# A change to a kernel

A Trainium2 kernel in raw Bass. Each change is traced through the code before it is run; then its result is given, and at the end why.

## The inputs

From the reference program:

~~~python
kernel_name = 'mk_gnn_resnorm_d2_gnn_r8_443f5c'
~~~

The reference program's inputs, by name, type and shape:

~~~text
x: float32 [12500, 128]
src: int32 [200000]
dst: int32 [200000]
edge_attr_16: float32 [200000, 16]
edge_type_9: int32 [200000]
L0_gnn_W_msg: float32 [128, 128]
L0_gnn_b_msg: float32 [128]
L0_gnn_edge_embed: float32 [9, 128]
L0_gnn_W_ih: float32 [384, 128]
L0_gnn_W_hh: float32 [384, 128]
L0_gnn_b_ih: float32 [384]
L0_gnn_b_hh: float32 [384]
L1_gnn_enc_w0: float32 [16, 128]
L1_gnn_enc_b0: float32 [128]
L1_gnn_w1_0: float32 [128, 256]
L1_gnn_b1_0: float32 [256]
L1_gnn_g0: float32 [256]
L1_gnn_be0: float32 [256]
L1_gnn_rm0: float32 [256]
L1_gnn_rv0: float32 [256]
L1_gnn_w2_0: float32 [256, 128]
L1_gnn_b2_0: float32 [128]
L1_gnn_enc_w: float32 [2, 16, 128]
L1_gnn_enc_b: float32 [2, 128]
L1_gnn_w1: float32 [2, 256, 256]
L1_gnn_b1: float32 [2, 256]
L1_gnn_g: float32 [2, 256]
L1_gnn_be: float32 [2, 256]
L1_gnn_rm: float32 [2, 256]
L1_gnn_rv: float32 [2, 256]
L1_gnn_w2: float32 [2, 256, 128]
L1_gnn_b2: float32 [2, 128]
~~~

## The kernel

This version passes the check below. Parts that the changes do not touch are left out, as marked.

~~~python
import concourse.bass as bass
from concourse import mybir
from concourse.alu_op_type import AluOpType as ALU
from contextlib import ExitStack
F32 = mybir.dt.float32
BF16 = mybir.dt.bfloat16
F16 = mybir.dt.float16
I32 = mybir.dt.int32
ACT = mybir.ActivationFunctionType
X = mybir.AxisListType.X
P = 128
N = 12500
NB = 98
# ... lines 14 to 16 left out
C = 1563
RW = 20
# ... lines 19 to 21 left out
GT = 4
GB = 7
NGR = NB // GB
J = 13
# ... lines 26 to 29 left out
K = 9
LT = 3
LR = 10
NS = NB * K
# ... lines 34 to 36 left out
SG = 25
BD = 4 * J
# ... lines 39 to 43 left out
QL = NS // LT
SQ = 4 * K // LT
KQ = K // LT
XC = 3 * P + 51
# ... lines 48 to 54 left out
NTP = 1664
NTF = 1624
W0 = 64
NBIN = NB + 1
# ... lines 59 to 68 left out
        self.sem, self.total = sem, 0
    def inc(self, n=1):
        self.total += n
        return self.sem, n
class Later:
    def __init__(self, s, more=0):
        self.sem, self.base = s.sem, (s.base if isinstance(s, Later) else s.total) + more
# ... lines 76 to 86 left out
    got, g0 = [], 0
# ... lines 88 to 95 left out
HU = 13
# ... lines 97 to 112 left out
        self.at = 4 * (u % HU)
# ... lines 114 to 116 left out
    got, c = [], 0
# ... lines 118 to 133 left out
    at, m, work = [], 0, 0
# ... lines 135 to 155 left out
    got = [by_counts.pop(0)]
# ... lines 157 to 175 left out
        at = 0 if x.u == 0 else QS0 if x.u == JX else 16 * x.u + 2
# ... lines 177 to 185 left out
SLOTS = first_schedule()
# ... lines 187 to 190 left out
    return sum(1 if x.dense else 2 for x, _ in NODE[:n + 1])
# ... lines 192 to 200 left out
        self.k, self.lay, pos = k, k // SG, k % SG
# ... lines 202 to 205 left out
        self.block0 = NB * self.lay + sum(4 if v < SG - 1 else 2 for v in ORDER[:pos])
        self.group0 = KQ * self.block0
GRP = [Group(k) for k in range(3 * SG)]
def group_of(r):
    return next(x for x in GRP if x.group0 <= r < x.group0 + x.groups)
# ... lines 211 to 221 left out
        self.sem, self.n = sem, 0
# ... lines 223 to 230 left out
        self.hot = sem(f"sort{d}_onehots")
# ... lines 232 to 239 left out
        self.got = [Later(r, 16 * passes * slot_rows(i)) for i, r in enumerate(rows)]
        self.hot = sem(f"{name}_onehots")
        self.mm = sem(f"{name}_sums")
        self.add = sem(f"{name}_added")
    def set(self, tiles, width, table, idx, rel, rows, small, types):
        self.tiles, self.width, self.table, self.idx, self.rel, self.rows = tiles, width, table, idx, rel, rows
# ... lines 246 to 257 left out
def general(nc, ctx, kept, used, gathers, x, dst, src, typ, ea, wmsgT, wihT, whhT, emb, bmsg, bih, bhh, encT, w1a, w1b, w2, pv, out):
    WM, WI, WH, EC, W1A, W1B, W2, MM, EB, PV, SCL, IOTA, DIF, TRI, IDN, ONE, V17, EP, ZER, FL, FW = kept.tensors
    PS = kept.banks
    spare = [Later(s) for s in used]
    def sb(name, shape, dt=F32):
        return ctx.enter_context(nc.sbuf_tensor(name, shape, dt))
    def new(name):
# ... lines 265 to 294 left out
        at = [0]
# ... lines 296 to 310 left out
    OH = [dw(248).bitcast(BF16)[:, 0:W5 * NBIN].rearrange("p (c b) -> p c b", b=NBIN) for _ in range(4)]
# ... lines 312 to 330 left out
    RELA = xr2(NTP // 2).bitcast(BF16)
# ... lines 332 to 336 left out
    XB = [dr(P) for _ in range(4)]
    XMT = [dr(2 * P) for _ in range(2)]
    RZ = [dr(2 * P) for _ in range(2)]
    TN = [dr(P) for _ in range(2)]
    DD = [dr(2 * P) for _ in range(2)]
# ... lines 342 to 387 left out
    n_in = sem("n_in")
    tanh_done = sem("tanh_done")
    xb_free = sem("xb_free")
    y_done = sem("y_done")
# ... lines 392 to 431 left out
        at = {}
# ... lines 433 to 515 left out
        for _ in range(NBIN):
# ... lines 517 to 553 left out
    def agg_vector(v, A, ready, after):
        base, top = A.table
        width = A.width
        def adds(q):
# ... lines 558 to 563 left out
            for j in range(n):
# ... lines 565 to 567 left out
                if A.small:
                    at, k, _ = A.small
# ... lines 570 to 632 left out
    def part1_vector(v):
# ... lines 634 to 692 left out
        for gr in range(NGR):
            yb, sts = Y[gr % 2], ST[gr % 2]
            for bi in range(GB):
                b = gr * GB + bi
                sl, s2 = b % 4, b % 2
                gb = PS[6 + s2]
# ... lines 699 to 727 left out
        for got in work:
# ... lines 729 to 775 left out
    def part2_vector(v):
        st = Count(step2)
        for lay in range(3):
# ... lines 779 to 782 left out
            def dense(k, step):
# ... lines 784 to 808 left out
                if step == 5 and fin:
# ... lines 810 to 812 left out
                    for j in range(nb):
                        v.tensor_scalar(y[:, j, :], y[:, j, :], stt[:, j, 6:7], stt[:, j, 7:8], ALU.subtract,
                                        ALU.mult).then_inc(fin_done.sem, 1)
# ... lines 816 to 827 left out
    def part1_scalar(s):
        s.wait_ge(scat_b.sem, scat_b.base + 16 * C)
        s.copy(BIG[32:41, NX:2 * NX], ZER[32:41, 0:1].broadcast_to([9, NX])).then_inc(cleared2.sem, 1)
        s.wait_ge(setup.sem, setup.base + SETUP_V17)
        s.copy(T17, V17[0:17, 2:3].broadcast_to([17, NP])).then_inc(cleared2.sem, 1)
# ... lines 833 to 836 left out
        def records(k):
# ... lines 838 to 841 left out
            s.copy(RECA[i][:, 0:u, 2:18], EAR[i][:, 0:u, :]).then_inc(rec_made.sem, 1)
            s.copy(RECA[i][:, 0:u, 0].bitcast(I32), DSTi[:, c0:c0 + u]).then_inc(rec_made.sem, 1)
            s.copy(RECA[i][:, 0:u, 1], RELS[:, c0:c0 + u]).then_inc(rec_made.sem, 1)
        records(0)
        made = 1
        for gr in range(NGR):
            sts = ST[gr % 2]
            for bi in range(GB):
                b = gr * GB + bi
                s2 = b % 2
                gb = PS[6 + s2]
# ... lines 853 to 855 left out
                s.copy(XMT[s2], PS[2 + s2][:, 0:2 * P]).then_inc(xmt_done.sem, 1)
                s.wait_ge(gates_done.sem, gates_done.base + b + 1)
                if b >= 2:
                    s.wait_ge(y_done.sem, y_done.base + b - 1)
                s.activation(RZ[s2], gb[:, 0:256], ACT.Sigmoid).then_inc(rz_done.sem, 1)
                s.wait_ge(n_in.sem, n_in.base + b + 1)
                s.activation(TN[s2], DD[s2][:, 0:P], ACT.Tanh).then_inc(tanh_done.sem, 1)
# ... lines 863 to 867 left out
            for bi in range(GB):
                b = gr * GB + bi
                s.wait_ge(x1t_done.sem, x1t_done.base + b + 1)
                s.copy(AGG[:, b * P:(b + 1) * P], PS[bi % 2][:, 0:P]).then_inc(agg_set.sem, 1)
# ... lines 872 to 876 left out
    def general_scalar(s):
        s.wait_ge(setup.sem, setup.base + SETUP_ZER)
        s.copy(AGG, ZER[:, 0:1].broadcast_to([P, NX])).then_inc(cleared.sem, 1)
        s.copy(BIG[32:41, NX:2 * NX], ZER[32:41, 0:1].broadcast_to([9, NX])).then_inc(cleared.sem, 1)
# ... lines 881 to 887 left out
    def part2_scalar(s):
        for lay in range(3):
# ... lines 890 to 893 left out
            def chunk(i):
                s.wait_ge(ra_in[i % 3].sem, ra_in[i % 3].base + 16 * (i // 3 + 1))
                s.copy(IDXA[:, RC * i:RC * (i + 1)], RAR[i % 3][:, :, 0].bitcast(I32)).then_inc(ra_made.sem, 1)
                s.copy(RELA[:, RC * i:RC * (i + 1)], RAR[i % 3][:, :, 1]).then_inc(ra_made.sem, 1)
# ... lines 898 to 926 left out
    def part1_tensor(t):
# ... lines 928 to 945 left out
        for gr in range(NGR):
            yb = Y[gr % 2]
            for bi in range(GB):
# ... lines 949 to 951 left out
                t4, gb = PS[2 + s2], PS[6 + s2]
# ... lines 953 to 959 left out
                if b >= 2:
                    t.wait_ge(y_done.sem, y_done.base + b - 1)
# ... lines 962 to 964 left out
                t.matmul(gb[:, 384:512], XMT[s2][:, 0:P], WH[:, 256:384], start=False, stop=True).then_inc(gates_done.sem, 1)
# ... lines 966 to 974 left out
        for got in work:
# ... lines 976 to 988 left out
        for lay in range(3):
# ... lines 990 to 1047 left out
        for lay in range(3):
# ... lines 1049 to 1056 left out
    def general_gpsimd(g):
        g.iota(IOTA[:], [[1, P]], base=0, channel_multiplier=0, allow_small_or_imprecise_dtypes=True).then_inc(iotas.sem, 1)
# ... lines 1059 to 1073 left out
    def part1_sync(y):
# ... lines 1075 to 1094 left out
        for gr in range(NGR):
            for bi in range(GB):
                b = gr * GB + bi
                if b >= 4:
                    y.wait_ge(xb_free.sem, xb_free.base + b - 3)
                y.dma_start(XB[b % 4], xv[b]).then_inc(xb_in[b % 4].sem, 16)
# ... lines 1101 to 1113 left out
        for lay in range(3):
# ... lines 1115 to 1159 left out
    def general_sync(y):
        for to, frm in ((DSTi, dst), (SRCi, src), (TYPi, typ)):
            y.dma_start(to, frm).then_inc(idx_in.sem, 16)
        for to, frm in ((WM[:], wmsgT), (WI[:], wihT), (WH[:], whhT), (EC[:], encT),
# ... lines 1164 to 1166 left out
                        (EB[32:41, 0, :], emb), (EB[32:41, 1, :], bmsg.broadcast_to([9, P])),
# ... lines 1168 to 1177 left out
def program(nc, x, dst, src, typ, ea, wmsgT, wihT, whhT, emb, bmsg, bih, bhh, encT, w1a, w1b, w2, pv, out):
    ctx = ExitStack()
    with ctx:
        def sb(name, shape, dt=F32, into=ctx):
            return into.enter_context(nc.sbuf_tensor(name, shape, dt))
# ... lines 1183 to 1187 left out
        Md = nc.dram_tensor("counts", (SG * P, BD * 512), BF16).ap()
        HDd = [nc.dram_tensor(f"h{i}_dense", (P * BD, 3 * P), BF16).ap() for i in range(3)]
        HGd = [nc.dram_tensor(f"h{i}_gathered", (NP - P * BD, 3 * P), BF16).ap() for i in range(3)]
# ... lines 1191 to 1200 left out
        WM = sb("WM", [P, P])
        WI = sb("WI", [P, 384])
        WH = sb("WH", [P, 384])
        EC = sb("EC", [P, 51])
# ... lines 1205 to 1207 left out
        MM = sb("MM", [51, 3, 256])
        EB = sb("EB", [96, 2, P])
        PV = sb("PV", [P, 33])
        SCL = sb("SCL", [P, 3, 4])
        IOTA = sb("IOTA", [P, P])
        DIF = sb("DIF", [P, P])
        TRI = sb("TRI", [P, P])
        IDN = sb("IDN", [P, P])
        ONE = sb("ONE", [P, P])
        V17 = sb("V17", [51, 4])
        EP = sb("EP", [P, 1])
        ZER = sb("ZER", [P, 1])
# ... lines 1220 to 1225 stand in the diff
        RELA = sb("RELA", [P, NS], F32, quick)
        ECT = sb("ECT", [51, P], F32, quick)
        front = ExitStack()
# ... lines 1229 to 1235 stand in the diff
        WMI = sb("WMI", [P, 384], F32, front)
        EBI = sb("EBI", [16, 512], F32, front)
        PADX = sb("PADX", [P, 3 * P], BF16, front)
        EBT = sb("EBT", [P, 16], F32, front)
        WMT = sb("WMT", [P, P], F32, front)
        IO256 = sb("IO256", [P, 256], F16, front)
# ... lines 1242 to 1248 stand in the diff
        PC = sb("PC", [P, 2, 4, 3, P], BF16, front)
        RT = sb("RT", [P, 4, P], F32, front)
        XT = sb("XT", [P, 2, 512], F32, front)
        MT = sb("MT", [P, 3, 2048], BF16, front)
        XPS = sb("XPS", [P, 3, 4, 3, P], BF16, front)
        CAR = sb("CAR", [P, 2, NB], F16, front)
        SELH = sb("SELH", [P, P], F16, front)
        IOTM = sb("IOTM", [P, NB], F16, front)
        I512 = sb("I512", [P, 512], F16, front)
        TRIH = sb("TRIH", [P, P], F16, front)
        ONEH = sb("ONEH", [P, P], F16, front)
        BRR = sb("BRR", [1, 512], F32, front)
        front.close()
# ... lines 1262 to 1264 left out
        BRI = DD[0:1, :, :].rearrange("p a b -> p (a b)")[:, 0:512]
        BRH = RZ[0:1, :, :].rearrange("p a b -> p (a b)")[:, 0:512]
# ... lines 1267 to 1273 left out
        big = carve(BIG2)
        mst0 = big(4 * 1024)
        B16 = big(CP // 2).bitcast(F16)
        DJ = big(CP // 2).bitcast(F16)
        RELS = big(CP // 2).bitcast(F16)
# ... lines 1279 to 1285 stand in the diff
        OH = [big(GT * NB // 2).bitcast(F16).rearrange("p (c b) -> p c b", b=NB) for _ in range(3)]
        PRD = [big(GT * NB).rearrange("p (c b) -> p c b", b=NB) for _ in range(2)]
        EAR = [big(64 * 16).rearrange("p (c w) -> p c w", w=16) for _ in range(2)]
        RECA = [big(64 * RW).rearrange("p (c w) -> p c w", w=RW) for _ in range(3)]
        recs0 = big(2 * 2 * 4 * HU * RW)
        RECS = [recs0[:, 8 * HU * RW * i:8 * HU * RW * (i + 1)].rearrange("p (j c w) -> p j c w", j=2, w=RW) for i in range(2)]
        DSF = [big(8 * HU).rearrange("p (j c) -> p j c", j=2) for _ in range(2)]
        OHS = [big(GT * 64).bitcast(BF16).rearrange("p (c b) -> p c b", b=P) for _ in range(3)]
        OHD = [big(256).bitcast(BF16) for _ in range(8)]
# ... lines 1295 to 1306 left out
        HP = sb("HP", [P, BD, 3, P], BF16, layers)
        MS = sb("MS", [P, MR, 4, MB, P], BF16, layers)
        GL = sb("GL", [P, LR, LT, 448], BF16, layers)
        SL = sb("SL", [P, LR, LT, P], BF16, layers)
# ... lines 1311 to 1319 left out
        RECL = sb("RECL", [P, 2, BD + 4 * K, RW], F32, layers)
        EAP = sb("EAP", [P, 2, BD + 4 * K, 3, 17], BF16, layers)
        ER = sb("ER", [P, BD + 4 * K, 17], F32, layers)
        OHL = sb("OHL", [P, 2, J, P], BF16, layers)
        CNT = sb("CNTQ", [51, SG + 1], F32, layers)
        layers.close()
        rec_l = RECL[:, :, :, :].rearrange("p a c w -> p (a c w)")
# ... lines 1327 to 1335 left out
        hot = sem("rank_onehots")
# ... lines 1337 to 1344 left out
        ohs = sem("cell_src")
# ... lines 1346 to 1357 left out
        q0_hot = sem("q0_onehots")
# ... lines 1359 to 1374 left out
        n_in = sem("n_in")
        tanh_done = sem("tanh_done")
        xb_free = sem("xb_free")
        y_done = sem("y_done")
# ... lines 1379 to 1393 left out
        row_hot = sem("row_onehots")
        row_sum = sem("row_sums")
        row_attr = sem("row_attrs")
# ... lines 1397 to 1404 left out
        ea3 = sem("ea_low")
        ohl = sem("attr_onehots")
# ... lines 1407 to 1433 left out
        def setup_vector(v):
            def own(instr):
                instr.then_inc(*dve.inc())
# ... lines 1437 to 1439 left out
            v.memset(NULA[:, :, 0:1].bitcast(I32), 512 * J).then_inc(*consts.inc())
            own(v.memset(PADX[:], 0.0))
            v.memset(ONE[:], 1.0).then_inc(*consts.inc())
            v.memset(EP[:], EPS).then_inc(*consts.inc())
            v.memset(ZER[:], 0.0).then_inc(*consts.inc())
            v.memset(ONEH[:], 1.0).then_inc(*consts.inc())
            v.wait_ge(iotas.sem, 6)
            v.tensor_scalar(TRIH[:], DIF[:], 0.0, None, ALU.is_ge).then_inc(*consts.inc())
# ... lines 1448 to 1453 stand in the diff
            own(v.tensor_scalar(TMPI, SRCi[:], 7, None, ALU.logical_shift_right))
            v.wait_ge(dve.sem, dve.total)
            own(v.tensor_copy(B16[:, 0:C], TMPI))
            v.wait_ge(dve.sem, dve.total)
            own(v.tensor_scalar(TMPI, DSTi[:], 9, None, ALU.logical_shift_right))
            v.wait_ge(dve.sem, dve.total)
            own(v.tensor_copy(DJ[:, 0:C], TMPI))
            v.wait_ge(dve.sem, dve.total)
            own(v.tensor_scalar(TMPI, SRCi[:], 127, None, ALU.bitwise_and))
            v.wait_ge(dve.sem, dve.total)
            v.tensor_copy(RELS[:, 0:C], TMPI).then_inc(*consts.inc())
            v.tensor_scalar(V17[:, 0:1], DIF[0:51, 0:1], 0.0, None, ALU.is_equal).then_inc(*consts.inc())
            v.tensor_scalar(V17[:, 1:2], DIF[0:51, 0:1], -16.0, None, ALU.is_equal).then_inc(*consts.inc())
            v.wait_ge(consts.sem, CONST_ALL)
            own(v.tensor_tensor(V17[:, 2:3], V17[:, 0:1], V17[:, 1:2], ALU.add))
        def order_vector(v):
            v.tensor_scalar(TYPF[:], TYPi, 0.0, 8.0, ALU.max, ALU.min).then_inc(*dve.inc())
            v.tensor_tensor(DREL[:], DSTi[:], N0B[:, 8:8 + C], ALU.subtract).then_inc(*flags.inc())
        def x_rest(v, i):
# ... lines 1473 to 1476 left out
            v.tensor_tensor(RT[:, 0:n, :], Y[:, i % 2, 0:n, :], PC[:, i % 2, 0:n, 0, :], ALU.subtract).then_inc(*rest1.inc())
        def x_low(v, i):
            v.wait_ge(part2.sem, i + 1)
            n = 4 if i < SG - 1 else 2
            v.tensor_tensor(PC[:, i % 2, 0:n, 2, :], RT[:, 0:n, :], PC[:, i % 2, 0:n, 1, :], ALU.subtract).then_inc(*part3.inc())
        def window_keys(v, w):
            mk, key, sl = MK[w.q % 2][:, 0:w.n], KEY[w.q % 2][:, 0:w.n], slice(w.lo, w.hi)
            if w.dense:
                v.tensor_scalar(mk, DJ[:, sl], float(w.q), None, ALU.is_equal).then_inc(*dve.inc())
            else:
                v.tensor_scalar(mk, DJ[:, sl], float(J), None, ALU.is_ge).then_inc(*dve.inc())
                v.wait_ge(dve.sem, dve.total)
                v.scalar_tensor_tensor(mk, B16[:, sl], float(NB), mk, ALU.is_lt, ALU.mult).then_inc(*dve.inc())
            v.wait_ge(dve.sem, dve.total)
            v.scalar_tensor_tensor(key, mk, -200.0, B16[:, sl], ALU.mult, ALU.add).then_inc(*dve.inc())
            v.wait_ge(dve.sem, dve.total)
        def window_places(v, w):
# ... lines 1494 to 1497 left out
            v.scalar_tensor_tensor(mk, r, float(128 if w.dense else 128 * K), mk, ALU.is_le, ALU.mult).then_inc(*dve.inc())
            ri, lo, hi = (i[:, 0:w.n] for i in RI)
            v.scalar_tensor_tensor(t1, b, float(SKEW), r, ALU.mult, ALU.add).then_inc(*dve.inc())
# ... lines 1501 to 1509 left out
            v.scalar_tensor_tensor(t1, lo, float(NTQ), b if w.dense else hi, ALU.mult, ALU.add).then_inc(*dve.inc())
            if not w.dense:
                v.wait_ge(dve.sem, dve.total)
                v.scalar_tensor_tensor(t2, b, float(K), t1, ALU.mult, ALU.add).then_inc(*dve.inc())
            t2 = t1 if w.dense else t2
            v.wait_ge(dve.sem, dve.total)
            v.tensor_tensor(TW[1][:, 0:w.n], t2, POSF[:, sl], ALU.subtract).then_inc(*dve.inc())
            v.wait_ge(dve.sem, dve.total)
            v.scalar_tensor_tensor(t3, TW[1][:, 0:w.n], float(NB * w.q if w.dense else ND), mk, ALU.add, ALU.mult).then_inc(*dve.inc())
# ... lines 1519 to 1521 left out
            a = WIN[w.q - 1].end if w.q else 0
            v.tensor_copy(POSI[:, a:w.end], POSF[:, a:w.end]).then_inc(*placed.inc())
        def rank_onehot(v, w, i):
# ... lines 1525 to 1533 stand in the diff
            if x.at == 0 and x.first:
                v.wait_ge(recs_in[k % 2].sem, loaded(k))
                if k >= 2:
                    v.wait_ge(ohd.sem, cells_to(last_unit(lambda y: y.half == k - 2)))
                w = 4 * HU if k % 2 == 0 else NB - 4 * HU
                for j in range(2 * x.pair, min(2 * x.pair + 2, JX)):
                    v.tensor_scalar(DSF[k % 2][:, j % 2, 0:w], RECS[k % 2][:, j % 2, 0:w, 0].bitcast(I32), float(-512 * j), None,
                                    ALU.add).then_inc(*dve.inc())
# ... lines 1542 to 1550 stand in the diff
                    v.wait_ge(mt.sem, c - 7)
                v.tensor_scalar(OHD[c % 8], I512[:], DSF[k % 2][:, par, x.at + i:x.at + i + 1], None,
                                ALU.is_equal).then_inc(*ohd.inc())
        def sort_vector(v):
            window_keys(v, WIN[0])
            rank_onehot(v, WIN[0], 0)
            for w in WIN:
                for i in range(w.groups):
# ... lines 1559 to 1568 left out
                    v.tensor_tensor(PRD[g % 2], PS[g % 2][:, 0:GT * NB].rearrange("p (c b) -> p c b", b=NB),
                                    OH[g % 3][:, :, :], ALU.mult).then_inc(*prod.inc())
# ... lines 1571 to 1583 left out
        def weights_vector(v):
# ... lines 1585 to 1589 left out
            for i in range(3):
                v.tensor_copy(EC3[:, i, :, :], EC[:, 17 * i:17 * i + 17].unsqueeze(1).broadcast_to([P, 3, 17])).then_inc(*weights_dve.inc())
# ... lines 1592 to 1607 left out
            for i in range(3):
                v.tensor_tensor(SCL[:, i, 0:2], SCL[:, i, 0:2], PV[:, 11 * i:11 * i + 2], ALU.mult).then_inc(*dve.inc())
                v.tensor_tensor(SCL[:, i, 2:4], PV[:, 11 * i + 8:11 * i + 10], PV[:, 11 * i + 4:11 * i + 6],
                                ALU.subtract).then_inc(*dve.inc())
            v.wait_ge(dve.sem, dve.total)
            for i in range(3):
                v.tensor_tensor(SCL[:, i, 2:4], SCL[:, i, 2:4], SCL[:, i, 0:2], ALU.mult).then_inc(*dve.inc())
# ... lines 1615 to 1617 left out
        def q0_rows(v, n):
# ... lines 1619 to 1626 left out
                v.wait_ge(q0_sum.sem, GATHERED[last_group(b)] + 1)
                v.tensor_reduce(row[:, 0:P], PS[b % 3][:, 0:3 * P].rearrange("p (a f) -> p f a", a=3), X,
                                ALU.add).then_inc(*q0_row.inc())
                types = PS[b % 3][:, 3 * P:3 * P + 9]
# ... lines 1631 to 1641 stand in the diff
                v.tensor_tensor(d, d, gb[:, 256:384], ALU.add).then_inc(*n_in.inc())
            if step == "row":
                x, i = NODE[n]
                y, st = Y[:, x.g % 2, i, :], ST[:, x.g % 2, i, :]
                if i == 0 and x.g >= 2:
# ... lines 1647 to 1658 stand in the diff
                v.bn_aggr(st[:, 6:8], st[:, 0:6]).then_inc(*stats_done.inc())
            if step == "norm":
                x = NGRP[n]
                st = ST[:, s2, 0:x.nb, :]
# ... lines 1663 to 1665 left out
                for i in range(x.nb):
                    y = Y[:, s2, i, :]
                    v.tensor_scalar(y, y, st[:, i, 6:7], st[:, i, 7:8], ALU.subtract, ALU.mult).then_inc(*norm_done.inc())
            if step == "rest":
# ... lines 1670 to 1672 left out
                v.tensor_tensor(RT[:, 0:nb, :], Y[:, s2, 0:nb, :], PC[:, s2, 0:nb, 0, :], ALU.subtract).then_inc(*rest1.inc())
            if step == "low":
                nb = NGRP[n].nb
                v.wait_ge(part2.sem, SG + n + 1)
# ... lines 1677 to 1684 stand in the diff
            q, dense, _ = SLOTS[k]
            if dense:
                if q >= DR:
                    v.wait_ge(q0_sum.sem, COUNTED[q - DR] + 1)
# ... lines 1689 to 1694 left out
        def first_vector(v):
            for i in range(4):
                v.wait_ge(m_out[i].sem, 16 * len(range(i, SG * J, 4)))
# ... lines 1698 to 1704 left out
            for k, (_, _, steps) in enumerate(SLOTS):
# ... lines 1706 to 1708 left out
                    node_vector(v, *step)
        def rows_onehot(v, r):
            x = group_of(r)
            g = r - x.group0
# ... lines 1713 to 1732 stand in the diff
                v.wait_ge(ea2.sem, k)
            v.tensor_tensor(ER[:, :, :], RECL[:, k % 2, :, 2:19], EAP[:, k % 2, :, 0, :], ALU.subtract).then_inc(*ea1r.inc())
# ... lines 1735 to 1741 stand in the diff
            if n >= 2:
                v.wait_ge(turned.sem, n - 1)
            bank = PS[3 + 4 * (n % 2)]
            if x.lay == 0:
                v.tensor_copy(ROW[:, n % 2, P:P + 51], bank[:, 3 * P:XC]).then_inc(*attr_red.inc())
# ... lines 1747 to 1749 left out
        def layer_vector(v, k):
            before = k - 1
            wb = GRP[before].w if k else 0
            def agg():
                v.wait_ge(turned.sem, GRP[before].block0 + GRP[before].nb)
# ... lines 1755 to 1761 left out
            def rest():
                if before // SG < 2:
# ... lines 1764 to 1767 left out
                    v.tensor_tensor(RL[:, 0:nb, :], PS[6][:, 0:wb].rearrange("p (d c) -> p d c", c=P),
                                    PCL[:, before % 2, 0:nb, 0, :], ALU.subtract).then_inc(*lr1.inc())
                else:
                    last_sum(before - 2 * SG)
            def low():
                if before // SG < 2:
                    nb = wb // P
                    v.wait_ge(lp2.sem, before + 1)
                    v.tensor_tensor(PCL[:, before % 2, 0:nb, 2, :], RL[:, 0:nb, :], PCL[:, before % 2, 0:nb, 1, :],
                                    ALU.subtract).then_inc(*lp3.inc())
# ... lines 1778 to 1794 left out
            def last_norm(f):
# ... lines 1796 to 1799 left out
                for i in range(nb):
                    y = YL[:, f % 2, i, :]
                    v.tensor_scalar(y, y, STL[:, f % 2, i, 6:7], STL[:, f % 2, i, 7:8], ALU.subtract, ALU.mult).then_inc(*fin_done.inc())
# ... lines 1803 to 1808 left out
            x = GRP[k]
# ... lines 1810 to 1814 left out
            for c in range(x.nb):
                if x.lay == 0 and x.block0 + c + 1 < NB:
                    cells_onehot(v, x.block0 + c + 1)
                if c == 0 and attrs:
                    attrs_rest(v, k + 1)
                while hot_so_far[0] < min(x.group0 + KQ * c + LEAD, x.group0 + x.groups if c == 0 else 3 * NB * KQ):
# ... lines 1821 to 1836 left out
            if k == SG + 4:
                v.wait_ge(flags_pe.sem, 2)
                v.tensor_scalar(FW[0:1, 7:8], PS[2][0:1, 0:1], float(E + NP), None, ALU.is_equal).then_inc(*dve.inc())
                v.tensor_scalar(FW[0:1, 6:7], PS[2][0:1, 1:2], float(E + PADS), None, ALU.is_equal).then_inc(*dve.inc())
                v.wait_ge(dve.sem, dve.total)
                v.tensor_tensor(FW[0:1, 5:6], FW[0:1, 6:7], FW[0:1, 7:8], ALU.mult).then_inc(*dve.inc())
# ... lines 1843 to 1858 left out
        def records_scalar(s, w):
# ... lines 1860 to 1864 left out
            s.copy(RECA[q % 3][:, 0:n, 2:18], EAR[q % 2][:, 0:n, :]).then_inc(*rec_made.inc())
            s.copy(RECA[q % 3][:, 0:n, 0].bitcast(I32), DSTi[:, a:w.end]).then_inc(*rec_made.inc())
            s.copy(RECA[q % 3][:, 0:n, 1], RELS[:, a:w.end]).then_inc(*rec_made.inc())
        def cells_scalar(s, m):
# ... lines 1869 to 1874 left out
            for i in range(x.n):
                c = x.c0 + i
                s.wait_ge(mt.sem, c + 1)
                s.copy(MT[:, m % 3, 512 * i:512 * (i + 1)], PS[2 + c % 4][:, :]).then_inc(*mt_out.inc())
# ... lines 1879 to 1881 left out
        def sums_scalar(s, j):
# ... lines 1883 to 1885 left out
            s.copy(XT[:, j % 2, :], PS[6 + j % 2][:, :]).then_inc(*acc_out.inc())
        def x_high(s, i):
# ... lines 1888 to 1891 left out
            s.copy(PC[:, i % 2, 0:n, 0, :], Y[:, i % 2, 0:n, :]).then_inc(*part1.inc())
        def x_mid(s, i):
            s.wait_ge(rest1.sem, i + 1)
            n = 4 if i < SG - 1 else 2
            s.copy(PC[:, i % 2, 0:n, 1, :], RT[:, 0:n, :]).then_inc(*part2.inc())
        def sort_scalar(s):
            s.wait_ge(consts.sem, CONST_ALL)
            for i in range(3):
                s.copy(RECA[i][:, :, 18:20], ONE[:, 0:1].unsqueeze(2).broadcast_to([P, 64, 2])).then_inc(*rec_made.inc())
# ... lines 1901 to 1919 left out
        def index_scalar(s, i):
            s.wait_ge(recx_in[i % 2].sem, 16 * (i // 2 + 1))
            s.activation(IDXA[:, IX * i:IX * (i + 1)], RECX[i % 2][:, :, 0].bitcast(I32), ACT.Copy, bias=-512.0 * J).then_inc(*idx_made.inc())
            s.copy(RELA[:, IX * i:IX * (i + 1)], RECX[i % 2][:, :, 1]).then_inc(*idx_made.inc())
        def node_scalar(s, step, n):
            s2 = n % 2
            if step == "turn":
                s.wait_ge(t4_done.sem, n + 1)
                if n >= 2:
                    s.wait_ge(gates_done.sem, n - 1)
                s.copy(T10[0:10, s2, :], PS[3][0:10, 2 * P:3 * P]).then_inc(*t10_done.inc())
                w = P if NODE[n][0].dense else 2 * P
# ... lines 1932 to 1943 stand in the diff
                s.wait_ge(stats_done.sem, x.n0 + x.nb)
                s.activation(st[:, :, 7], st[:, :, 7], ACT.Sqrt, bias=EP[:, 0:1]).then_inc(*std_done.inc())
            if step == "high":
                x = NGRP[n]
# ... lines 1948 to 1950 left out
                s.copy(PC[:, s2, 0:x.nb, 0, :], Y[:, s2, 0:x.nb, :]).then_inc(*part1.inc())
            if step == "rest":
# ... lines 1953 to 1955 left out
                s.copy(XT[:, s2, 0:NGRP[n].w], PS[4][:, 0:NGRP[n].w]).then_inc(*xt_done.inc())
            if step == "mid":
                s.wait_ge(rest1.sem, SG + n + 1)
                s.copy(PC[:, s2, 0:NGRP[n].nb, 1, :], RT[:, 0:NGRP[n].nb, :]).then_inc(*part2.inc())
        def first_scalar(s):
            s.wait_ge(w_in.sem, 192)
            for i in range(3):
                s.activation(SCL[:, i, 0:2], PV[:, 11 * i + 6:11 * i + 8], ACT.Sqrt, bias=EP[:, 0:1]).then_inc(*weights_act.inc())
            for k, (_, _, steps) in enumerate(SLOTS):
                for i in INDEX_AT[k]:
# ... lines 1966 to 1971 stand in the diff
            wb = GRP[before].w if k else 0
            nb = wb // P
            if k and before < SG:
                s.wait_ge(attr_all.sem, GRP[before].block0 + GRP[before].nb)
# ... lines 1976 to 1980 left out
            for e in ([0, 1] if k == 0 else [k + 1] if k + 1 < SG else []):
                s.wait_ge(recl_in[e % 2].sem, 32 * (e // 2 + 1))
                if e >= 2:
                    s.wait_ge(row_attr.sem, GRP[e - 2].group0 + GRP[e - 2].groups)
# ... lines 1985 to 1991 stand in the diff
                s.wait_ge(hid_mm.sem, 2 * before + i + 1)
                if before:
                    s.wait_ge(out_mm.sem, before)
# ... lines 1995 to 2005 left out
            if not fin:
                s.wait_ge(tr_mm.sem, before + 1)
                if before >= 2:
                    s.wait_ge(hb_out[before % 2].sem, 16 * (before // 2))
# ... lines 2010 to 2015 stand in the diff
                s.activation(STL[:, f % 2, 0:nb, 7], STL[:, f % 2, 0:nb, 7], ACT.Sqrt, bias=EP[:, 0:1]).then_inc(*dev_done.inc())
        def quick_scalar(s):
            sort_scalar(s)
# ... lines 2019 to 2023 left out
        def ranks_tensor(t, w, i):
            g = w.g0 + i
            r = PS[g % 2][:, 0:GT * NB].rearrange("p (c b) -> p c b", b=NB)
            oh = OH[g % 3]
            t.wait_ge(hot.sem, g + 1)
# ... lines 2029 to 2032 left out
            for c in range(GT - 1):
                got = t.matmul(r[:, c + 1:GT, :], ONEH[:], oh[:, c, :].unsqueeze(1).broadcast_to([P, GT - 1 - c, NB]),
                               start=False, stop=fresh and c == GT - 2, skip_group_check=True)
            if not fresh:
                t.wait_ge(car.sem, CARRY[g - 1][1])
                got = t.matmul(r, SELH[:], CAR[:, (g - 1) % 2, :].unsqueeze(1).broadcast_to([P, GT, NB]),
                               start=False, stop=True, skip_group_check=True)
            got.then_inc(*rank.inc())
        def cells_tensor(t, m):
            x = UNITS[m]
            t.wait_ge(ohs.sem, m + 1)
            for i in range(x.n):
# ... lines 2045 to 2048 left out
                t.matmul(PS[2 + c % 4][:, :], OHS[m % 3][:, i, :], OHD[c % 8], start=True, stop=True).then_inc(*mt.inc())
# ... lines 2050 to 2095 left out
        def node_tensor(t, step, n):
            s2 = n % 2
            if step == "turn":
# ... lines 2099 to 2102 left out
                t.transpose(t4[:, 0:P], XB[:, n % 4, :], IDN[:])
# ... lines 2104 to 2106 left out
                t.transpose(t4[0:10, 2 * P:3 * P], SUMR[:, s2, P:P + 10], IDN[:]).then_inc(*t4_done.inc())
            if step == "gates":
                gb = PS[6 + s2]
                x, i = NODE[n]
# ... lines 2111 to 2117 stand in the diff
                t.matmul(gb[:, :], T10[0:10, s2, :], EBI[0:10, :], start=True, stop=False)
                t.matmul(gb[:, 0:384], msg, WMI[:], start=False, stop=False)
                t.matmul(gb[:, 0:256], XMT[:, s2, 0:P], WH[:, 0:256], start=False, stop=False)
                t.matmul(gb[:, 384:512], XMT[:, s2, 0:P], WH[:, 256:384], start=False, stop=True).then_inc(*gates_done.inc())
# ... lines 2122 to 2129 left out
        def first_counted(t, q):
            n, r, k, at = tiles_of(q, C), q % DR, (q + 2) // 4, (q + 2) % 4
            t.wait_ge(q0_hot.sem, 2 * (COUNTED[q] + 1))
# ... lines 2133 to 2143 left out
        def first_gathered(t, q):
            n, r, k, at = tiles_of(q, C), (q - QS0) % QR, (q + 2) // 4, (q + 2) % 4
            t.wait_ge(rows_in[r].sem, rows_value(q - QS0, QR))
            t.wait_ge(q0_hot.sem, 2 * (GATHERED[q] + 1))
# ... lines 2148 to 2171 left out
        def turn_tensor(t, x, c):
            n = x.block0 + c
# ... lines 2174 to 2182 left out
        def mlp_tensor(t, step, before):
            lb, wb, nb = GRP[before].lay, GRP[before].w, GRP[before].nb
# ... lines 2185 to 2207 left out
        def encoded_tensor(t, before):
            t.wait_ge(t51_done.sem, before + 1)
            t.matmul(PS[before % 2][:, 0:GRP[before].w], ECT[:], T51[:, before % 2, 0:GRP[before].w], start=False, stop=True,
                     skip_group_check=True).then_inc(*enc_mm.inc())
        def rows_tensor(t, x, g):
# ... lines 2213 to 2215 left out
            t.wait_ge(rows_in[r % LR].sem, first_rows(r % LR) + 16 * LT * (r // LR + 1))
            t.wait_ge(row_hot.sem, r + 1)
            if x.lay == 0:
                t.wait_ge(row_attr.sem, r + 1)
# ... lines 2220 to 2224 left out
            got.then_inc(*row_sum.inc())
            if x.lay == 0 and at == 0:
                t.wait_ge(ohl.sem, n + 1)
                t.wait_ge(ea3.sem, x.k + 1)
# ... lines 2229 to 2275 left out
        def quick_gpsimd(g):
            g.iota(IOTA[:], [[1, P]], base=0, channel_multiplier=0, allow_small_or_imprecise_dtypes=True).then_inc(*iotas.inc())
# ... lines 2278 to 2281 left out
            g.iota(IO256[:], [[1, 256]], base=0, channel_multiplier=0, allow_small_or_imprecise_dtypes=True).then_inc(*iotas.inc())
# ... lines 2283 to 2291 left out
            for i in range(4):
                g.wait_ge(m_out[i].sem, 16 * len(range(i, SG * J, 4)))
# ... lines 2294 to 2311 left out
            for lay in range(3):
# ... lines 2313 to 2315 left out
                for x in GRP[SG * lay:SG * (lay + 1)]:
                    for r in range(x.group0, x.group0 + x.groups):
                        a = LT * (SQ * x.u + r - x.group0)
                        if r >= LR:
                            g.wait_ge(row_sum.sem, r - LR + 1)
                        for i in range(LT):
                            g.indirect_dma_start(
                                out=GL[:, r % LR, i, 0:3 * P], out_offset=None, in_=HGd[lay],
                                in_offset=bass.IndirectOffsetOnAxis(ap=IDXA[:, a + i:a + i + 1], axis=0)).then_inc(*rows_in[r % LR].inc(16))
            g.wait_ge(row_sum.sem, 3 * QL)
# ... lines 2326 to 2331 left out
        def cell_records_sync(y, k):
# ... lines 2333 to 2336 left out
            if k >= 2:
                y.wait_ge(ohs.sem, last_unit(lambda z: z.half == k - 2) + 1)
            at, w = (0, 4 * HU) if k % 2 == 0 else (4 * HU, NB - 4 * HU)
            for j in range(first, min(first + 2, JX)):
                y.dma_start(RECS[k % 2][:, j % 2, 0:w, :], RAv[:, NB * j + at:NB * j + at + w, :]).then_inc(*recs_in[k % 2].inc(16))
# ... lines 2342 to 2430 left out
        def node_sync(y, step, n):
            s2 = n % 2
            if step == "sum":
                x, i = NODE[n]
                if n + 2 < NB:
                    if n >= 2:
                        y.wait_ge(xb_free.sem, n - 1)
                    z, k = NODE[n + 2]
                    y.dma_start(XB[:, (n + 2) % 4, :], xv[4 * z.u + k]).then_inc(*xb_in[(n + 2) % 4].inc(16))
# ... lines 2440 to 2457 left out
        def first_sync(y):
# ... lines 2459 to 2461 left out
            for n in range(2):
                y.dma_start(XB[:, n, :], xv[4 * NODE[n][0].u + NODE[n][1]]).then_inc(*xb_in[n].inc(16))
            for i in range(3):
                y.wait_ge(scat[i].sem, scattered(24 - (24 - i) % 3))
            for i in range(4):
                y.wait_ge(m_out[i].sem, 16 * len(range(i, SG * J, 4)))
# ... lines 2468 to 2487 left out
        def cell_attrs_sync(y, k):
            n, u = GRP[k].nb, GRP[k].u
            if k >= 2:
                y.wait_ge(ea1r.sem, k - 1)
                y.wait_ge(ohl.sem, GRP[k - 2].block0 + GRP[k - 2].nb)
            y.dma_start(RECL[:, k % 2, 0:BD, :].rearrange("p (j c) w -> p j c w", c=4)[:, :, 0:n, :],
                        RAv[:, 0:ND, :].rearrange("p (j c) w -> p j c w", c=NB)[:, :, 4 * u:4 * u + n, :]).then_inc(*recl_in[k % 2].inc(16))
            y.dma_start(RECL[:, k % 2, BD:BD + n * K, :], RAv[:, ND + 4 * K * u:ND + 4 * K * u + n * K, :]).then_inc(*recl_in[k % 2].inc(16))
# ... lines 2496 to 2662 left out
~~~

## The check

Each version is built for the chip and then run in the instruction-level simulator with its race detector on. The run must end, and the outputs must be finite and agree with the reference within bounds. A version can fail by a data race, a semaphore race, a deadlock, NaN or inf, wrong values, a read of memory that it has not written, or a refusal by the build. The simulator fills memory that was never written with NaN and refuses most reads of bytes that still belong to an earlier tile.

## Change 1, to the kernel above

~~~diff
--- before.py
+++ after.py
@@ -1220,6 +1220,7 @@
         FL = sb("FL", [1, 8], I32)
         FW = sb("FW", [P, 8])
         NCNT = sb("NCNT", [P, NB])
+        IOTH = sb("IOTH", [P, P], F16)
         PS = [ctx.enter_context(nc.psum_tensor(f"ps{i}", [P, 512], F32)) for i in range(8)]
         quick = ExitStack()
         IDXA = sb("IDXA", [P, NS], I32, quick)
@@ -1229,7 +1230,7 @@
         BIG2 = sb("BIG2", [P, 2 * NX], F32, front)
         DSTi = sb("DSTq", [P, C], I32, front)
         SRCi = sb("SRCq", [P, C], I32, front)
-        DREL = sb("DREL", [P, C], F16, front)
+        DREL = sb("DREL", [P, C], F32, front)
         TYPF = sb("TYPF", [P, C], F16, front)
         SUMR = sb("SUMR", [P, 2, 144], F32, front)
         T10 = sb("T10", [16, 2, P], F32, front)
@@ -1242,7 +1243,6 @@
         XB = sb("XB", [P, 4, P], F32, front)
         XMT = sb("XMT", [P, 2, 2 * P], F32, front)
         RZ = sb("RZ", [P, 2, 2 * P], F32, front)
-        TN = sb("TN", [P, 2, P], F32, front)
         DD = sb("DD", [P, 2, 2 * P], F32, front)
         ST = sb("ST", [P, 2, 4, 8], F32, front)
         Y = sb("Y", [P, 2, 4, P], F32, front)
@@ -1279,7 +1279,7 @@
         POSF = big(CP)
         POSI = big(C).bitcast(I32)
         MK = [big(80) for _ in range(2)]
-        KEY = [big(40).bitcast(F16) for _ in range(2)]
+        KEY = [big(80) for _ in range(2)]
         RNK = [big(80) for _ in range(2)]
         TW = [big(80) for _ in range(3)]
         RI = [big(80).bitcast(I32) for _ in range(3)]
@@ -1448,6 +1448,7 @@
             v.tensor_scalar(IDN[:], DIF[:], 0.0, None, ALU.is_equal).then_inc(*consts.inc())
             v.tensor_scalar(SELH[:], DIF[:, P - 1:P].broadcast_to([P, P]), 0.0, None, ALU.is_equal).then_inc(*consts.inc())
             own(v.tensor_scalar(IOTM[:], IOTA[:, 0:NB], -200.0, None, ALU.add))
+            own(v.tensor_copy(IOTH[:], IOTA[:]))
             own(v.memset(B16[:, C:CP], float(NB)))
             own(v.memset(DJ[:, C:CP], 0.0))
             v.wait_ge(idx_in.sem, 48)
@@ -1525,9 +1526,10 @@
             g = w.g0 + i
             if g >= 3:
                 v.wait_ge(rank.sem, g - 2)
-            key = KEY[w.q % 2][:, GT * i:GT * i + GT]
-            v.tensor_tensor(OH[g % 3][:, :, :], key.unsqueeze(2).broadcast_to([P, GT, NB]),
-                            IOTM[:, :].unsqueeze(1).broadcast_to([P, GT, NB]), ALU.is_equal).then_inc(*hot.inc())
+            for c in range(GT):
+                at = GT * i + c
+                got = v.tensor_scalar(OH[g % 3][:, c, :], IOTM[:, :], KEY[w.q % 2][:, at:at + 1], None, ALU.is_equal)
+            got.then_inc(*hot.inc())
         def cells_vector(v, m):
             x = UNITS[m]
             k, par = x.half, x.j % 2
@@ -1542,9 +1544,9 @@
                 v.wait_ge(dve.sem, dve.total)
             if m >= 3:
                 v.wait_ge(mt.sem, cells_to(m - 3))
-            rel = RECS[k % 2][:, par, x.at:x.at + x.n, 1]
-            v.tensor_tensor(OHS[m % 3][:, 0:x.n, :], rel.unsqueeze(2).broadcast_to([P, x.n, P]),
-                            IOTA[:, :].unsqueeze(1).broadcast_to([P, x.n, P]), ALU.is_equal).then_inc(*ohs.inc())
+            for i in range(x.n):
+                got = v.tensor_scalar(OHS[m % 3][:, i, :], IOTH[:, :], RECS[k % 2][:, par, x.at + i, 1:2], None, ALU.is_equal)
+            got.then_inc(*ohs.inc())
             for i in range(x.n):
                 c = x.c0 + i
                 if c >= 8:
@@ -1631,11 +1633,11 @@
             v.tensor_scalar(row[:, P:P + 9], types, 0.0, 0.0, ALU.add, ALU.add, accum_out=NCNT[:, b:b + 1]).then_inc(*q0_row.inc())
         def node_vector(v, step, n):
             s2 = n % 2
-            d, e = DD[:, s2, 0:P], DD[:, s2, P:2 * P]
+            d, gb = DD[:, s2, 0:P], PS[6 + s2]
+            less, more, new = gb[:, 0:P], gb[:, 256:384], gb[:, 384:512]
             if step == "sum":
                 q0_rows(v, n)
             if step == "new":
-                gb = PS[6 + s2]
                 v.wait_ge(rz_done.sem, n + 1)
                 v.tensor_tensor(d, RZ[:, s2, 0:P], gb[:, 384:512], ALU.mult).then_inc(*dve.inc())
                 v.wait_ge(dve.sem, dve.total)
@@ -1647,12 +1649,12 @@
                     v.wait_ge(x1_out[x.g % 2].sem, stored(x.g - 2))
                     v.wait_ge(x1t_done.sem, x.g - 1)
                 v.wait_ge(tanh_done.sem, n + 1)
-                v.tensor_tensor(d, XB[:, n % 4, :], TN[:, s2, :], ALU.subtract).then_inc(*dve.inc())
-                v.tensor_tensor(e, XB[:, n % 4, :], TN[:, s2, :], ALU.add).then_inc(*dve.inc())
+                v.tensor_tensor(less, XB[:, n % 4, :], new, ALU.subtract).then_inc(*dve.inc())
+                v.tensor_tensor(more, XB[:, n % 4, :], new, ALU.add).then_inc(*dve.inc())
                 v.wait_ge(dve.sem, dve.total)
-                v.tensor_tensor(d, d, RZ[:, s2, P:2 * P], ALU.mult).then_inc(*xb_free.inc())
+                v.tensor_tensor(d, less, RZ[:, s2, P:2 * P], ALU.mult).then_inc(*xb_free.inc())
                 v.wait_ge(xb_free.sem, n + 1)
-                v.tensor_tensor(y, d, e, ALU.add).then_inc(*y_done.inc())
+                v.tensor_tensor(y, d, more, ALU.add).then_inc(*y_done.inc())
                 v.wait_ge(y_done.sem, n + 1)
                 v.bn_stats(st[:, 0:6], y).then_inc(*dve.inc())
                 v.wait_ge(dve.sem, dve.total)
@@ -1677,8 +1679,9 @@
                 v.tensor_tensor(PC[:, s2, 0:nb, 2, :], RT[:, 0:nb, :], PC[:, s2, 0:nb, 1, :], ALU.subtract).then_inc(*part3.inc())
         def first_onehots(v, q, hot, types):
             n = tiles_of(q, C)
-            v.tensor_tensor(hot[:, 0:n, :], IO256[:, :].unsqueeze(1).broadcast_to([P, n, 256]),
-                            DREL[:, GT * q:GT * q + n].unsqueeze(2).broadcast_to([P, n, 256]), ALU.is_equal).then_inc(*q0_hot.inc())
+            for i in range(n):
+                got = v.tensor_scalar(hot[:, i, :], IO256[:, :], DREL[:, GT * q + i:GT * q + i + 1], None, ALU.is_equal)
+            got.then_inc(*q0_hot.inc())
             v.tensor_tensor(types[:, 0:n, :], IO256[:, 0:9].unsqueeze(1).broadcast_to([P, n, 9]),
                             TYPF[:, GT * q:GT * q + n].unsqueeze(2).broadcast_to([P, n, 9]), ALU.is_equal).then_inc(*q0_hot.inc())
         def slot_onehots(v, k):
@@ -1713,20 +1716,18 @@
             q = SQ * x.u + g
             if r >= LR:
                 v.wait_ge(row_sum.sem, r - LR + 1)
-            if x.lay == 0:
-                v.tensor_copy(GL[:, r % LR, :, 3 * P:XC], EAP[:, x.k % 2, BD + LT * g:BD + LT * g + LT, :, :].rearrange(
-                    "p c r k -> p c (r k)")).then_inc(*row_attr.inc())
-            v.tensor_tensor(SL[:, r % LR, :, :], RELA[:, LT * q:LT * q + LT].unsqueeze(2).broadcast_to([P, LT, P]),
-                            IOTA[:, :].unsqueeze(1).broadcast_to([P, LT, P]), ALU.is_equal).then_inc(*row_hot.inc())
+            for i in range(LT):
+                got = v.tensor_scalar(SL[:, r % LR, i, :], IOTH[:, :], RELA[:, LT * q + i:LT * q + i + 1], None, ALU.is_equal)
+            got.then_inc(*row_hot.inc())
         def cells_onehot(v, n):
             x = next(y for y in GRP if y.block0 <= n < y.block0 + y.nb)
             if n == x.block0:
                 v.wait_ge(recl_in[x.k % 2].sem, 32 * (x.k // 2 + 1))
             if n >= 2:
                 v.wait_ge(attr.sem, n - 1)
-            v.tensor_tensor(OHL[:, n % 2, :, :],
-                            RECL[:, x.k % 2, 0:BD, 1].rearrange("p (j c) -> p j c", c=4)[:, :, n - x.block0].unsqueeze(2).broadcast_to([P, J, P]),
-                            IOTA[:, :].unsqueeze(1).broadcast_to([P, J, P]), ALU.is_equal).then_inc(*ohl.inc())
+            for j in range(J):
+                got = v.tensor_scalar(OHL[:, n % 2, j, :], IOTH[:, :], RECL[:, x.k % 2, 4 * j + n - x.block0, 1:2], None, ALU.is_equal)
+            got.then_inc(*ohl.inc())
         def attrs_rest(v, k):
             v.wait_ge(ea1.sem, k + 1)
             if k:
@@ -1735,7 +1736,6 @@
         def attrs_low(v, k):
             v.wait_ge(ea2.sem, k + 1)
             v.tensor_tensor(EAP[:, k % 2, :, 2, :], ER[:, :, :], EAP[:, k % 2, :, 1, :], ALU.subtract).then_inc(*ea3.inc())
-            v.wait_ge(ea3.sem, k + 1)
         def rows_reduced(v, x, c):
             n = x.block0 + c
             v.wait_ge(row_sum.sem, x.group0 + KQ * (c + 1))
@@ -1932,12 +1932,10 @@
                 s.copy(XMT[:, s2, 0:w], PS[3][:, 0:w]).then_inc(*xmt_done.inc())
             if step == "gates":
                 s.wait_ge(gates_done.sem, n + 1)
-                if n >= 2:
-                    s.wait_ge(y_done.sem, n - 1)
                 s.activation(RZ[:, s2, :], PS[6 + s2][:, 0:256], ACT.Sigmoid).then_inc(*rz_done.inc())
             if step == "new":
                 s.wait_ge(n_in.sem, n + 1)
-                s.activation(TN[:, s2, :], DD[:, s2, 0:P], ACT.Tanh).then_inc(*tanh_done.inc())
+                s.activation(PS[6 + s2][:, 384:512], DD[:, s2, 0:P], ACT.Tanh).then_inc(*tanh_done.inc())
             if step == "dev":
                 x = NGRP[n]
                 st = ST[:, s2, 0:x.nb, :]
@@ -1966,6 +1964,17 @@
                     index_scalar(s, i)
                 for step in steps:
                     node_scalar(s, *step)
+        attrs_so_far = [0]
+        def row_attrs_scalar(s, upto):
+            while attrs_so_far[0] < min(upto, QL):
+                r = attrs_so_far[0]
+                x = group_of(r)
+                at = BD + LT * (r - x.group0)
+                s.wait_ge(ea3.sem, x.k + 1)
+                if r >= LR:
+                    s.wait_ge(row_sum.sem, r - LR + 1)
+                s.copy(GL[:, r % LR, :, 3 * P:XC], EAP[:, x.k % 2, at:at + LT, :, :].rearrange("p c r k -> p c (r k)")).then_inc(*row_attr.inc())
+                attrs_so_far[0] += 1
         def layer_scalar(s, k):
             before = k - 1
             fin = before // SG == 2
@@ -1985,7 +1994,10 @@
                 s.copy(EAP[:, e % 2, :, 0, :], RECL[:, e % 2, :, 2:19]).then_inc(*ea1.inc())
                 s.wait_ge(ea1r.sem, e + 1)
                 s.copy(EAP[:, e % 2, :, 1, :], ER[:, :, :]).then_inc(*ea2.inc())
+                if e == 0:
+                    row_attrs_scalar(s, LR)
             if not k:
+                row_attrs_scalar(s, min(GRP[1].group0 + LR, GRP[2].group0))
                 return
             lb = before // SG
             for i in range(2):
@@ -2010,6 +2022,8 @@
                 s.copy(PCL[:, before % 2, 0:nb, 0, :], PS[6][:, 0:wb].rearrange("p (d c) -> p d c", c=P)).then_inc(*lp1.inc())
                 s.wait_ge(lr1.sem, before + 1)
                 s.copy(PCL[:, before % 2, 0:nb, 1, :], RL[:, 0:nb, :]).then_inc(*lp2.inc())
+                if k < SG:
+                    row_attrs_scalar(s, min(GRP[k + 1].group0 + LR, GRP[k + 2].group0))
             else:
                 f = before - 2 * SG
                 s.wait_ge(var_done.sem, GRP[before].block0 - 2 * NB + nb)
@@ -2111,7 +2125,7 @@
                 t.wait_ge(xmt_done.sem, n + 1)
                 t.wait_ge(t10_done.sem, n + 1)
                 if n >= 2:
-                    t.wait_ge(n_in.sem, n - 1)
+                    t.wait_ge(y_done.sem, n - 1)
                 if x.dense:
                     t.wait_ge(ad_in[x.u % 2].sem, 16 * (x.u // 2 + 1))
                 msg = ADB[:, x.u % 2, P * i:P * (i + 1)] if x.dense else XMT[:, s2, P:2 * P]
~~~

### Trace

1. Diff in order.
- New persistent `IOTH` (F16 copy of IOTA). `DREL` becomes F32, `TN` is dropped, and `KEY` is carved at 80 words each.
- `rank_onehot`, `cells_vector`, `first_onehots`, `rows_onehot` and `cells_onehot` turn one `tensor_tensor` into several `tensor_scalar`, with the increment on the last.
- Node `row` step: `less`, `more` and `new` live in PS[6+s2], columns 0:128, 256:384 and 384:512.
- `attrs_low` loses its `ea3` wait. Scalar `gates` loses its `y_done` wait, and tanh writes PSUM.
- `row_attrs_scalar` takes over the GL attribute copies (`row_attr`), called at k=0 and at each layer end for k < SG.
- Tensor `gates` waits `y_done` n-1 instead of `n_in` n-1.

2. Space, per partition. Front after the change: BIG2 100352 (NX taken as 98*128), DSTi+SRCi 12504, DREL 6252, TYPF 3126, SUMR..T10 2176, WMI..IO256 5440, XB/XMT/RZ/DD 8192, ST+Y 4352, PC 6144, RT 2048, XT 4096, MT 12288, XPS 9216, small F16 tables 2380, BRR 2048; the sum is 180614. The quick stack adds 7568. Printed persistent tensors add about 11104, plus 256 for IOTH. That is about 199542 against roughly 212992, leaving about 13 KB for the hidden W1A, W1B, W2. Three tensors of 3072 bytes would fit, but their lines are left out. Net growth is 3126-1024+256 = 2358 bytes.

3. Does the BIG2 carve overflow? With CP about 1568, in words: 4096+2352+1568+1563, then MK 160, KEY 160, RNK 160, TW 240, RI 240, OH 588, PRD 784, EAR 2048, RECA 3840, RECS 4160, DSF 208, OHS 768, OHD 2048. The total is 24983 of 25088, so it fits by about 105 words on that CP and on the NX taken in step 2.

4. One-hot operands. The pointer scalars are `KEY[..][:, at:at+1]`, `RECS[.., 1:2]`, `RECL[.., 1:2]`, `RELA` and `DREL`, all F32 and [P,1]. The surrounding code already feeds `DSF` that way. F16 tables hold 0..255 and -200..-103 exactly. KEY is B16 or B16-200, and F32 holds it. `DREL` is written under the same name by `order_vector`, converting on write. Values agree with the old form.

5. IOTH: `own(v.tensor_copy(IOTH[:], IOTA[:]))` follows `v.wait_ge(iotas.sem, 6)`, and later `v.wait_ge(dve.sem, dve.total)` covers the write before any `cells_vector`.

6. Only the last of GT, x.n, LT or J instructions increments. Can a consumer see an earlier slice unfinished? The Trainium skill's PSUM page states that VectorE's queue is strict FIFO, and all the slices are equal-shaped writes of one engine; the increment sits on an engine instruction, so it fires at completion. The slices are disjoint and none reads another, so no same-engine read-after-write arises.

7. Gate banks, n=0: sigmoid reads 0:256, then `rz_done`. Vector multiplies RZ by 384:512 and waits `dve`, later adds 256:384 and posts `n_in`. ACT then writes tanh into 384:512 and posts `tanh_done`. Vector waits it and writes 0:128 and 256:384. The sigmoid's read of 0:128 precedes through `rz_done`. Each `tensor_tensor` has one PSUM input and another in SBUF: XB with new, less with RZ, d with more. All are F32 writes, hence legal.

8. n=2 reuses PS[6]. Tensor waits `y_done` >= 1, meaning node 0's final read of `more`; `less` was read before `xb_free` 1, which vector awaited. The first matmul has `start=True` over the whole bank, so VectorE data there does not accumulate. n=97 waits for 96, i.e. node 95, in PS[7].

9. Removed scalar `y_done` wait: does RZ stay safe? `gates_done` n+1 is posted after tensor's `y_done` >= n-1 wait, and RZ's reader n-2 precedes `y_done`. DD is ordered likewise through `rz_done`. The chain closes it.

10. Could tensor's later wait cycle? `y_done` for node n-2 needs that node's scalar tanh and vector row, plus `x1t_done` of group g-2. The old scalar stream also held node n behind `y_done` n-1. The slot step order is left out; nothing printed closes a cycle.

11. Attribute rows, k=0. Scalar makes e=0, then copies rows 0..9 after `ea3` >= 1. It then makes e=1, whose `ea1r` >= 2 comes from `attrs_rest(1)` at c==0. Then it copies up to min(12+10, 24)=22: rows 10 and 11 wait `row_sum` 1 and 2, and row 12 waits `ea3` >= 2. All of group 0 is released before that `ea3` wait, so vector can finish group 0.

12. k=1: e=2 waits `row_attr` >= 12, already 22. Rows 22 and 23 come only at the layer end, after `lr1` >= 1. Vector's `rows_reduced` for c=3 needs `row_sum` 24, while c=2 needs 21. Thus `rest()` must run before that reduction and tensor's MLP steps before row 22. The placement lines are left out, but the ten-row lead leaves slots c=0..2 for it. Last: k=23 copies up to min(298, 294)=294 if the two-block group stands last; the `QL` cap holds at k=24.

13. Dropped `ea3` wait: ER is rewritten by `attrs_rest(k+1)` after `attrs_low(k)` read it. It waits `ea1` >= k+2, posted by scalar after `row_attrs_scalar` waited `ea3` >= k+1 for group k's rows. For k=0 the call inside `e == 0` does this. So the order survives. The copies read EAP after the same wait, and overwriting EAP two groups later waits `row_attr`.

14. GL columns 384:435: scalar waits `row_sum` r-9 before overwriting slot r%10, tensor waits `row_attr` r+1, and the gathers fill 0:384 only. No overlap.

15. Weighing: no certain fault emerges. The riskiest new access is tanh and `less`/`more` in the gate bank, closed by `t.wait_ge(y_done.sem, n - 1)`. The remaining doubt is a deadlock through the late row copies of step 12, then space. A pass is the forecast.

Verdict before the run: it passes the check (chance of passing: 77 in 100).

### Result

The version passed the check. It also gave the right result on a Trainium2 chip.

## Why change 1 passed

A near version deadlocked:

~~~text
DeadlockException: Deadlock detected!
simulate(): machine quiescent with 21 timeline(s) still parked — deadlock:
  Core 0: PL waits for PE, PE waits for ACT, ACT waits for DVE, DVE waits for PL.
  The program has branches, so an instruction said to be still to come may never run.
  Core 0: PL is stuck at I-76079 (RegisterMove, just before kernel.py:2336): row_sums (Sem209) is 132 and must be >= 133. PE I-49969 (Matmult, kernel.py:2237) would add 1, but comes 11 instructions after I-49956, where PE is stuck; 751 more instructions would add to it.
[cut]
~~~

From that version to this one:

~~~diff
--- before.py
+++ after.py
@@ -1998,5 +1998,5 @@
                     row_attrs_scalar(s, LR)
             if not k:
-                row_attrs_scalar(s, GRP[1].group0 + LR)
+                row_attrs_scalar(s, min(GRP[1].group0 + LR, GRP[2].group0))
                 return
             lb = before // SG
@@ -2024,5 +2024,5 @@
                 s.copy(PCL[:, before % 2, 0:nb, 1, :], RL[:, 0:nb, :]).then_inc(*lp2.inc())
                 if k < SG:
-                    row_attrs_scalar(s, GRP[k + 1].group0 + LR)
+                    row_attrs_scalar(s, min(GRP[k + 1].group0 + LR, GRP[k + 2].group0))
             else:
                 f = before - 2 * SG
~~~

The weak place is how far ACT runs ahead in `row_attrs_scalar`. Row r waits `s.wait_ge(ea3.sem, x.k + 1)`. ACT itself starts the EAP of group k+2 only in `layer_scalar(k + 1)`, after the call that ends layer k. So that call must not enter group k+2.

A four-block group has 12 rows and LR is 10, which keeps `GRP[k + 1].group0 + LR` inside group k+1. The two-block group has 6 rows, so the same target runs 4 rows into the next group. `min(..., GRP[k + 2].group0)` stops it.

The near version lacks that cap. Its message has `row_sums` at 132, which is 11 × 12. Likely GRP[11] is the short group, with rows 132 to 137. At the end of layer 10 the target is 142, and row 138 needs `ea3` >= 13, which needs `ea1` from ACT's own next layer. PE then likely waits for ACT's layer-11 work. PL waits for 133 sums, the wait of row 142, and DVE waits for PL. The message names the engine cycle, not ACT's wait, and `ORDER` is left out. The rule comes from the code. If GRP[11] is short, the first capped call is inert: 22 is below 24.

The trace in hindsight. The forecast was right, but step 12, which had to decide it, closed only half of the risk. It traced full groups and then took "k=23 copies up to min(298, 294)=294 if the two-block group stands last". In that placement the `QL` cap of 294 would stop the near version as well, so its deadlock shows that the short group is not last. With GRP[11] short, k=23 copies to min(292, 294) = 292. No trip put a 6-row group at k+1 before the last place, where `GRP[k + 2].group0` alone does the work.

On the NX and CP that steps 2 and 3 take, these two recount correctly, as do steps 7 to 9, 11, 13 and 14. Steps 2, 10 and 12 rested on left-out lines; the pass settles their doubts over space, slot order and the late copies.

To carry over. When an engine gains a run-ahead loop with a fixed lead, test it at the shortest group: the lead must not reach an item whose inputs that same engine produces only later in its own stream.
